# A change to a kernel

A Trainium2 kernel in raw Bass. Each change is traced through the code before it is run; then its result is given, and at the end why.

## The inputs

The reference program's inputs, by name, type and shape:

~~~text
L0_attn_a_h: float32 [8, 512, 128]
L0_attn_a_Wqvk: float32 [128, 384]
L0_attn_a_Wo: float32 [128, 128]
L0_attn_b_Wq: float32 [128, 128]
L0_attn_b_bq: float32 [128]
L0_attn_b_Wdown: float32 [128, 32]
L0_attn_b_bdown: float32 [32]
L0_attn_b_Wup: float32 [32, 256]
L0_attn_b_bup: float32 [256]
L0_attn_b_Wout: float32 [128, 128]
L0_attn_b_bout: float32 [128]
L0_ffn_gate_w: float32 [128, 24]
L0_ffn_gate_b: float32 [24]
L0_ffn_w1: float32 [24, 128, 512]
L0_ffn_b1: float32 [24, 512]
L0_ffn_w2: float32 [24, 512, 128]
L0_ffn_b2: float32 [24, 128]
~~~

## The kernel

This version passes the check below. Parts that the changes do not touch are left out, as marked.

~~~python
import math
from contextlib import ExitStack
import concourse.bass as bass
from concourse import mybir
F32 = mybir.dt.float32
BF16 = mybir.dt.bfloat16
I32 = mybir.dt.int32
ALU = mybir.AluOpType
ACT = mybir.ActivationFunctionType
AX = mybir.AxisListType
P = 128
D = 128
BATCH, SEQ = 8, 512
TILES = BATCH * SEQ // P
TPB = SEQ // P
H, HD = 16, 8
QUADS = H // 4
# ... lines 18 to 23 left out
QS_RING, KT_RING, V_RING = 4, 4, 12
RING = 2 * TPB
EPS = 1e-5
NEG = -1e30
SLOTS = 6
HEADW = 64
HALF = 64
K48 = SLOTS * HD
LATENT = 32
NE, FF = 24, 512
FC = FF // P
GT = 4
TOKENS = TILES * P
REGION = TOKENS + P
DUMMY = NE * REGION
ROW_W = D + 2
STEP = 8
ROW_TILES = STEP * -(-((2 * TOKENS - NE) // P + NE) // STEP)
# ... lines 42 to 44 left out
def hybrid_layer(nc, h, Wqvk, Wo, gate_w, gate_b, w1, w2pack, b1, b2, Wq, bq, Wdown, bdown, Wup, bup, Wout, bout, out):
    ctx = ExitStack()
    with ctx:
        def sb(name, shape, dt=F32):
            return ctx.enter_context(nc.sbuf_tensor(name, shape, dt))
        def ps(name, shape, dt=F32):
            return ctx.enter_context(nc.psum_tensor(name, shape, dt))
        def sem(name):
            return ctx.enter_context(nc.semaphore(name))
        X = sb("X", [P, TILES, D])
        NHALF = sb("NHALF", [P, GT])
        ONE = sb("ONE", [P, 1])
        IDF = sb("IDF", [P, P])
        IDB = sb("IDB", [P, P], BF16)
# ... lines 59 to 63 left out
        WO = sb("WO", [D, D])
# ... lines 65 to 73 left out
        V = sb("V", [P, V_RING, H, HD + 1])
# ... lines 75 to 78 left out
        OS = sb("OS", [P, 2, SEQ])
        RS = sb("RS", [P, 4 * TPB])
        WV = sb("WV", [P, TPB, D])
        WVT = sb("WVT", [D, TPB, P])
        XG = sb("XG", [P, 2, GT, 2, ROW_W])
        XGT = sb("XGT", [D, GT, P])
# ... lines 85 to 89 left out
        GW = sb("GW", [D, NE])
        GB = sb("GB", [P, NE])
        ONER = sb("ONER", [1, P])
        UT = sb("UT", [P, P], BF16)
        ONESB = sb("ONESB", [P, P], BF16)
        STAT = sb("STAT", [P, GT, 6])
        MEAN = sb("MEAN", [P, RING, 2])
        RSD = sb("RSD", [P, RING])
        SHIFT = sb("SHIFT", [P, RING])
        STG = sb("STG", [P, GT, 6])
        MEG = sb("MEG", [P, GT, 2])
        RSG = sb("RSG", [P, GT])
        SHG = sb("SHG", [P, GT])
        RSG1 = sb("RSG1", [P, GT])
# ... lines 104 to 108 left out
        MSK = sb("MSK", [P, GT, NE], BF16)
# ... lines 110 to 122 left out
        ERF = sb("ERF", [ROW_TILES, 2])
        EJ = sb("EJ", [1, ROW_TILES], I32)
        RJ = sb("RJ", [1, ROW_TILES], I32)
# ... lines 126 to 133 left out
        XIT = sb("XIT", [D, 2, P])
# ... lines 135 to 137 left out
        HT = QT[:, :, :, :, :].rearrange("p a g s t -> p (a g s t)").bitcast(F32).rearrange("p (a c t) -> p a c t", a=2, c=FC)
# ... lines 139 to 141 left out
        YC = in_keys.rearrange("p (a k t d) -> p a k t d", a=4, k=2, t=GT)
# ... lines 143 to 146 left out
        f_var = sem("f_var")
        f_pow = sem("f_pow")
        f_rstd = sem("f_rstd")
        r_stat = sem("r_stat")
        r_var = sem("r_var")
        r_g1 = sem("r_g1")
        r_g2 = sem("r_g2")
# ... lines 154 to 159 stand in the diff
        r_xT = sem("r_xT")
        r_xTc = sem("r_xTc")
        r_lg = sem("r_lg")
        r_link = sem("r_link")
        r_mask = sem("r_mask")
        r_top = sem("r_top")
# ... lines 166 to 189 left out
        f_yc = [[sem(f"f_yc{ph}{i}") for i in range(2 + 2 * ph)] for ph in range(2)]
        f_ysum = sem("f_ysum")
        f_done = sem("f_done")
# ... lines 193 to 195 left out
        GROUPS = TILES // GT
# ... lines 197 to 205 left out
        LT = sb("LT", [LATENT + 1, 2, P])
        QKR = in_keys[:, 0:16 * D].rearrange("p (a b h d) -> p a b h d", a=RING, b=2, h=H)
        VB = spent_qk[:, 0:8 * D].rearrange("p (a h d) -> p a h d", a=RING, h=H)
        PROD = weights[:, 8 * FF:16 * FF].rearrange("p (a h g d) -> p a h g d", a=2, h=H, g=H)
        ATT = spent_qk[:, 12 * D:16 * D].rearrange("p (a h g) -> p a h g", a=2, h=H)
# ... lines 211 to 217 stand in the diff
        b_w_in = sem("b_w_in")
        b_const = sem("b_const")
        b_xs = sem("b_xs")
        b_xsT = sem("b_xsT")
        b_xst = sem("b_xst")
        b_ql = sem("b_ql")
        b_lat = sem("b_lat")
        b_kv = sem("b_kv")
        b_qk = sem("b_qk")
        b_v = sem("b_v")
        b_prod = sem("b_prod")
        b_att = sem("b_att")
# ... lines 230 to 236 stand in the diff
        b_wvT = sem("b_wvT")
        b_wvt = sem("b_wvt")
        b_o = sem("b_o")
        b_x = sem("b_x")
        banks = [ps(f"bank{i}", [P, SEQ]) for i in range(8)]
# ... lines 242 to 246 left out
            n = math.prod(shape)
            x = psG[:, at:at + n]
            return x if len(shape) == 1 else x.rearrange("p (a b) -> p a b", a=shape[0])
        LG, CAND = choice(0, GT, NE), choice(9 * NE, GT, NE)
        O1H = [FIRST, choice(13 * NE, GT, NE)]
# ... lines 252 to 257 stand in the diff
        const_a = sem("const_a")
        const_ready = sem("const_ready")
        xn_done = sem("xn_done")
        xT_done = sem("xT_done")
        xT_copied = sem("xT_copied")
# ... lines 263 to 296 left out
        def wait(eng, semaphore, n):
            if not isinstance(n, int) or n > 0:
                eng.wait_ge(semaphore, n)
        def exists(T):
            return not isinstance(T, int) or 0 <= T < TILES
        def routed(n):
            return not isinstance(n, int) or 0 <= n < TILES // GT
# ... lines 304 to 343 left out
        def tiles_at(x, T, count=1):
            return x[:, bass.ds(T, count), :]
        def row_at(x, T):
            return x[:, bass.ds(T, 1), :].rearrange("p a d -> p (a d)")
        def group_stats(dve, n, T0, par, i):
            if i == 0:
                wait(dve, f_var, n)
            if i < 2:
                for t in range(2 * i, 2 * i + 2):
                    a = dve.bn_stats(STAT[:, t, :], row_at(X, T0 + t))
# ... lines 354 to 357 left out
            if i >= 2:
                a = dve.bn_aggr(MEAN[:, par * GT + i - 2, :], STAT[:, i - 2, :])
            if i == 5:
                a.then_inc(f_var, 1)
        def deviation(pool, n, stats, rsd, shift, var_done, power_done, done):
            pool.wait_ge(var_done, n + 1)
            pool.tensor_scalar(rsd, stats[:, :, 1], EPS, None, ALU.add).then_inc(power_done, 1)
            pool.tensor_scalar(shift, stats[:, :, 0], -1.0, None, ALU.mult).then_inc(power_done, 1)
            pool.wait_ge(power_done, n * 3 + 2)
            pool.tensor_tensor(rsd, rsd, NHALF[:, :], ALU.pow).then_inc(power_done, 1)
            pool.wait_ge(power_done, n * 3 + 3)
            pool.tensor_tensor(shift, shift, rsd, ALU.mult).then_inc(done, 1)
# ... lines 370 to 375 stand in the diff
            if i < 2:
                for t in range(2 * i, 2 * i + 2):
                    a = dve.bn_stats(STG[:, t, :], row_at(X, T0 + t))
                if i == 1:
                    a.then_inc(r_stat, 1)
            if i == 2:
                dve.wait_ge(r_stat, n + 1)
                wait(dve, r_xg, n)
            if i >= 2:
                a = dve.bn_aggr(MEG[:, i - 2, :], STG[:, i - 2, :])
            if i == 5:
                a.then_inc(r_var, 1)
        def route_deviation(pool, n):
            wait(pool, r_xg, n)
            deviation(pool, n, MEG, RSG[:, :], SHG[:, :], r_var, r_pow, r_rstd)
        def route_normalize(act, n, par, T0, t):
            if t == 0:
                wait(act, r_scat[par], 16 * GT * (n - par))
                act.wait_ge(r_rstd, n + 1)
            a = act.activation(XG[:, par, t, 0, 0:D], row_at(X, T0 + t), ACT.Identity, scale=RSG[:, t:t + 1],
                               bias=SHG[:, t:t + 1])
            if t == GT - 1:
                a.then_inc(r_xg, 1)
        def route_numbers(pool, n, par, T0):
            wait(pool, r_scat[par], 16 * GT * (n - par))
            pool.tensor_copy(XG_I[:, par, :, :, D + 1], tiles_at(DEST, T0, GT)).then_inc(r_number, 1)
        def route_transpose(pe, n, par):
            pe.wait_ge(r_xg, n + 1)
            wait(pe, r_pos, n)
            for t in range(GT):
                mm = pe.transpose(psG[:, t * P:(t + 1) * P], XG[:, par, t, 0, 0:D], IDF[:, :])
            mm.then_inc(r_xT, 1)
        def route_copy(act, n):
            act.wait_ge(r_xT, n + 1)
            act.activation(XGT[:, :, :], psG[:, :].rearrange("p (t c) -> p t c", t=GT), ACT.Copy).then_inc(r_xTc, 1)
        def route_second(act, n, par):
            act.wait_ge(r_xg, n + 1)
            act.activation(XG[:, par, :, 1, 0:D], XG[:, par, :, 0, 0:D], ACT.Copy).then_inc(r_xg2, 1)
        def route_logits(pe, n):
            pe.wait_ge(r_xTc, n + 1)
            for t in range(GT):
                mm = pe.matmul(psG[:, t * NE:(t + 1) * NE], XGT[:, t, :], GW[:, :], start=True, stop=True)
            mm.then_inc(r_lg, 1)
        def linker(dve, done, base):
            count = [0]
            def link(ins):
                count[0] += 1
                ins.then_inc(done, 1)
                dve.wait_ge(done, base + count[0])
# ... lines 425 to 429 left out
        def route_top(dve, n, i):
            k = 0 if i < 7 else 1
            wait(dve, r_link, R_LINKS * n + i)
            if i == 0:
                dve.wait_ge(r_lg, n + 1)
                a = dve.tensor_tensor(LG[:, :, :], psG[:, 0:GT * NE].rearrange("p (t e) -> p t e", e=NE), over_t(GB[:, :]), ALU.add)
            if i in (1, 7):
                a = dve.tensor_reduce(TOP[:, k, :], LG[:, :, :], AX.X, ALU.max)
            if i in (2, 8):
                a = dve.tensor_tensor(CAND[:, :, :], LG[:, :, :], over_e(TOP[:, k, :]), ALU.is_lt)
            if i in (3, 9):
                a = dve.scalar_tensor_tensor(CAND[:, :, :], CAND[:, :, :], float(NE), over_t(IOTA_E[:, :]), ALU.mult, ALU.add)
            if i in (4, 10):
                a = dve.tensor_reduce(IDX[:, :], CAND[:, :, :], AX.X, ALU.min)
            if i in (5, 11):
                a = dve.tensor_tensor(O1H[k][:, :, :], over_t(IOTA_E[:, :]), over_e(IDX[:, :]), ALU.is_equal)
            if i == 6:
                a = dve.scalar_tensor_tensor(LG[:, :, :], O1H[0][:, :, :], NEG, LG[:, :, :], ALU.mult, ALU.add)
            if i == 7:
                a = dve.tensor_reduce(TOP2, LG[:, :, :], AX.X, ALU.max)
            a.then_inc(r_link, 1)
            if i == 8:
                dve.tensor_tensor(TDIF[:, :], TOP2, TOP[:, 0, :], ALU.subtract).then_inc(r_top, 1)
            if i == 11:
                dve.wait_ge(r_link, R_LINKS * n + 12)
                dve.tensor_tensor(MSK[:, :, :], O1H[0][:, :, :], O1H[1][:, :, :], ALU.add).then_inc(r_mask, 1)
        def route_exp(act, n):
            act.wait_ge(r_top, n + 1)
            act.activation(EXPD[:, :], TDIF[:, :], ACT.Exp).then_inc(r_exp, 1)
        def route_ranks(pe, n):
            pe.wait_ge(r_mask, n + 1)
            for t in range(GT + 1):
                out_ = psG[:, (GT + t) * NE:(GT + t + 1) * NE]
                for b in range(t):
                    mm = pe.matmul(out_, ONESB[:, :], MSK[:, b, :], start=(b == 0), stop=(t == GT and b == t - 1))
                if t < GT:
                    mm = pe.matmul(out_, UT[:, :], MSK[:, t, :], start=(t == 0), stop=True)
            mm.then_inc(r_rank, 1)
        def route_rows(dve, n, par, i):
            wait(dve, r_link, R_LINKS * n + 12 + min(i, 3))
            if i == 0:
                dve.wait_ge(r_rank, n + 1)
                ranks = psG[:, GT * NE:2 * GT * NE].rearrange("p (t e) -> p t e", e=NE)
                dve.tensor_tensor(CAND[:, :, :], ranks, over_t(RUN[:, :]), ALU.add)
                dve.tensor_tensor(RANKS[:, :, :], ranks, over_t(RUN[:, :]), ALU.add).then_inc(r_link, 1)
                dve.wait_ge(r_exp, n + 1)
                dve.tensor_scalar(EXP1[:, :], EXPD[:, :], 1.0, None, ALU.add).then_inc(r_g1, 1)
            if i == 1:
                dve.tensor_tensor(RUN[:, :], RUN[:, :], psG[:, 2 * GT * NE:(2 * GT + 1) * NE], ALU.add)
                dve.tensor_tensor(O1H[0][:, :, :], O1H[0][:, :, :], CAND, ALU.mult)
                c = dve.tensor_tensor(O1H[1], O1H[1], RANKS[:, :, :], ALU.mult)
                c.then_inc(r_link, 1)
                dve.wait_ge(r_g1, n + 1)
                dve.reciprocal(XG[:, par, :, 0, D], EXP1[:, :]).then_inc(r_g2, 1)
            if i == 2:
                for k in range(2):
                    c = dve.tensor_reduce(POSF[:, :, k], O1H[k][:, :, :], AX.X, ALU.add)
                c.then_inc(r_link, 1)
                dve.wait_ge(r_g2, n + 1)
# ... lines 489 to 498 stand in the diff
                a = act.activation(row_at(X, T0 + t), row_at(X, T0 + t), ACT.Identity, scale=RSG1[:, t:t + 1], bias=SHG[:, t:t + 1])
            a.then_inc(r_xadd, 1)
        def route_keep(eng, n, par, T0):
            eng.tensor_tensor(tiles_at(X, T0, GT), tiles_at(X, T0, GT), XG[:, par, :, 0, 0:D], ALU.add).then_inc(r_xadd, 1)
        def route_settle(pool, n):
# ... lines 504 to 507 left out
        def route_send(pool, n, par, rows):
            for t, k in rows:
# ... lines 510 to 512 left out
        def expert_tables(dve, ph):
            link = linker(dve, e_link, E_LINKS * ph)
            dve.wait_ge(r_link, R_LINKS * GROUPS * (ph + 1))
            rows = slice(0, ROW_TILES)
            link(dve.tensor_tensor(CE[:, :], RUN[rows, :], RUN0[rows, :], ALU.subtract))
            dve.tensor_copy(PADR[:, :], RUN[0:1, :]).then_inc(e_pad, 1)
            link(dve.tensor_scalar(TI[:, :], CE[:, :], float(P - 1), None, ALU.add))
            link(dve.tensor_scalar(TI[:, :], TI[:, :], 7, None, ALU.arith_shift_right))
            link(dve.tensor_copy(TF[:, :], TI[:, :]))
            link(dve.tensor_tensor_scan(TEND[:, :], ONES_E[:, :], TF[:, :], 0.0, ALU.mult, ALU.add))
            link(dve.tensor_scalar(CMP[:, :], TEND[:, :], IOTA_J[:, :], None, ALU.is_le))
            dve.tensor_scalar(TF[:, :], TF[:, :], -float(P), float(REGION), ALU.mult, ALU.add)
            link(dve.tensor_reduce(ERF[:, 0:1], CMP[:, :], AX.X, ALU.add))
            link(dve.tensor_tensor(CMP[:, :], CMP[:, :], TF[:, :], ALU.mult))
            link(dve.tensor_reduce(ERF[:, 1:2], CMP[:, :], AX.X, ALU.add))
            dve.scalar_tensor_tensor(ERF[:, 1:2], IOTA_J[:, :], float(P), ERF[:, 1:2], ALU.mult, ALU.add).then_inc(e_flat, 1)
# ... lines 529 to 533 left out
        def numbers(eng, name, table, most, count=STEP):
            regs = [eng.alloc_register(f"{name}{u}") for u in range(count)]
            def read(j0):
                eng.load(regs, table[0:1, bass.ds(j0, count)])
                return [eng.snap(r, min_val=0, max_val=most) for r in regs]
            return read
        def over_rows(eng, body, head=None):
# ... lines 541 to 544 left out
            with eng.Fori(1, rounds - 1) as i:
# ... lines 546 to 556 left out
        def sent_before(eng, ph, j, u, back):
            if not (isinstance(j, int) and j < back and ph == 0):
                v = (u - back) % STEP
                eng.wait_ge(f_ys[v], per_buffer(ph, j - back, v, 1))
        def pad_rows(eng, ph, half):
            name = f"end{ph}{half}_"
            ends = numbers(eng, name, PADR, DUMMY - P, NE // 2)
            for r in ends(half * NE // 2):
                eng.dma_start(rows_in[bass.ds(r, P), :], PAD[:, :]).then_inc(e_padded, 16)
        def fetch(eng, ph, g, k):
            buffers = len(f_yc[ph])
            before = ph * GROUPS + max(g + 1 - buffers, 0)
            if before > 0:
                eng.wait_ge(f_done, before)
            eng.dma_start(YC[:, 4 - buffers + g % buffers, k, :, :],
                          rows_out_v[:, k, g * GT:(g + 1) * GT, :]).then_inc(f_yc[ph][g % buffers], 16)
        def experts_sp(sp, ph):
# ... lines 574 to 581 left out
            def load(j, u, first):
                sent_before(sp, ph, j, u, STEP)
                e, r = now["experts"][u], now["rows"][u]
                sp.dma_start(XI[:, u, :], rows_in[bass.ds(r, P), :]).then_inc(f_load[u], 16)
                sp.dma_start(W1[:, u, :], w1[bass.ds(e, 1), :, :].rearrange("a p n -> (a p) n")).then_inc(f_load[u], 16)
            experts, rows = numbers(sp, f"sp_expert{ph}_", EJ, NE - 1), numbers(sp, f"sp_row{ph}_", RJ, DUMMY)
            over_rows(sp, load, lambda j: {"experts": experts(j), "rows": rows(j)})
            def send_group(g):
                sp.wait_ge(f_done, GROUPS + g + 1)
                sp.dma_start(out_v[:, g * GT:(g + 1) * GT, :], X[:, g * GT:(g + 1) * GT, :]).then_inc(out_sent, 16)
# ... lines 592 to 602 left out
        def experts_pool(pool, ph):
            base = ph * ROW_TILES
            def body(j, u, first):
                pool.wait_ge(f_y, base + j + 1)
                wait(pool, e_settled, base + j)
                pool.tensor_tensor(SETTLE[:, 0:1], ONE[:, :], ONE[:, :], ALU.mult).then_inc(e_settled, 1)
# ... lines 609 to 612 left out
        def experts_act(act, ph):
# ... lines 614 to 619 left out
            def gelu(j, u, first):
                e = now["experts"][u]
                act.wait_ge(f_up, base + j + 1)
                for c in range(FC):
                    a = act.activation(HT[:, u % 2, c, :], psH[u % 2][:, c * P:(c + 1) * P], ACT.Gelu,
                                       bias=B1[:, bass.ds(e * FC + c, 1)])
# ... lines 626 to 633 left out
        def experts_pe(pe, ph):
            base = ph * ROW_TILES
            def turn(j, u, first):
                pe.wait_ge(f_load[u], per_buffer(ph, j, u, 2))
                pe.transpose(psXI[u % 2][:, 0:P], XI[:, u, 0:D], IDF[:, :]).then_inc(f_xiT, 1)
            def up(j, u, first):
                pe.wait_ge(f_xit, base + j + 1)
                for c in range(FC):
                    mm = pe.matmul(psH[u % 2][:, c * P:(c + 1) * P], W1[:, u, c * P:(c + 1) * P], XIT[:, u % 2, :],
                                   start=True, stop=True)
                mm.then_inc(f_up, 1)
            def down(j, u, first):
# ... lines 646 to 649 left out
                for c in range(FC):
                    mm = pe.matmul(psY[u % 2][:, 0:D], HT[:, u % 2, c, :],
                                   W2[:, bass.ds(e, 1), c * D:(c + 1) * D].rearrange("p a d -> p (a d)"),
                                   start=(c == 0), stop=(c == FC - 1))
                mm.then_inc(f_down, 1)
# ... lines 655 to 661 left out
            for i in range(2):
                mm = pe.matmul(psG[0:1, i * P:i * P + ROW_TILES], ERF[:, i:i + 1], IDF[0:ROW_TILES, 0:ROW_TILES],
                               start=True, stop=True)
            mm.then_inc(e_turned, 1)
# ... lines 666 to 671 left out
            over_rows(pe, body, lambda j: {"experts": experts(j)})
        def combine(eng, ph, g, par):
            n = ph * GROUPS + g
            x = tiles_at(X, GT * g, GT)
            buffers = len(f_yc[ph])
            y = YC[:, 4 - buffers + par]
            wait(eng, f_done, n)
            eng.wait_ge(f_yc[ph][par], (g - par) * (32 // buffers) + 32)
            eng.tensor_tensor(y[:, 0], y[:, 0], y[:, 1], ALU.add).then_inc(f_ysum, 1)
            eng.wait_ge(f_ysum, n + 1)
            eng.tensor_tensor(x, x, y[:, 0], ALU.add).then_inc(f_done, 1)
        def experts_dve(dve, ph):
            base = ph * ROW_TILES
            def xi_copy(j, u, first):
                dve.wait_ge(f_xiT, base + j + 1)
                dve.tensor_copy(XIT[:, u % 2, :], psXI[u % 2][:, 0:P]).then_inc(f_xit, 1)
            def gated(j, u, first):
                e = now["experts"][u]
                dve.wait_ge(f_down, base + j + 1)
                dve.tensor_tensor(YB[:, u % 2, :], psY[u % 2][:, 0:D], B2R[:, bass.ds(e * D, D)], ALU.add).then_inc(f_biased, 1)
                sent_before(dve, ph, j, u, 4)
                dve.wait_ge(f_biased, base + j + 1)
                dve.tensor_scalar(Y[:, u % 4, :], YB[:, u % 2, :], XI[:, u, D:D + 1], None, ALU.mult).then_inc(f_y, 1)
# ... lines 695 to 704 left out
            dve.wait_ge(r_xadd, GROUPS * (ph + 1))
# ... lines 706 to 713 left out
        def attb_pool(pool):
            def products(T, s):
                par, heads = s % 2, H // 4
                q, k = (QKR[:, s, i] for i in range(2))
                pool.wait_ge(b_qk, 2 * (T + 1))
                wait(pool, b_att, T - 1)
                for a in range(0, H, heads):
                    pool.tensor_tensor(PROD[:, par, a:a + heads], q[:, a:a + heads].unsqueeze(2).broadcast_to([P, heads, H, HD]),
                                       k.unsqueeze(1).broadcast_to([P, heads, H, HD]), ALU.mult).then_inc(b_prod, 1)
# ... lines 723 to 745 stand in the diff
                pe.wait_ge(b_xs, T + 1)
                wait(pe, b_v, T - 1)
                pe.transpose(psP[s % 2][:, 0:P], XS[:, s % 2, :], IDF[:, :]).then_inc(b_xsT, 1)
            def queries(T, s):
                ps_ = psP[s % 2]
# ... lines 751 to 757 left out
            def turn_out(T, s):
                pe.wait_ge(b_wv, T + 1)
                wait(pe, b_x, T)
                pe.transpose(psF[:, 0:P], BWV[:, s % 2, :], IDF[:, :]).then_inc(b_wvT, 1)
            def project_out(T, s):
                pe.wait_ge(b_wvt, T + 1)
                pe.matmul(psF[:, 0:D], BWVT[:, s % 2, :], BO_W[:, :], start=True, stop=False)
                pe.matmul(psF[:, 0:D], ONER[:, :], BO_B[:, :], start=False, stop=True).then_inc(b_o, 1)
            def total(T, s, half):
# ... lines 767 to 776 stand in the diff
                if exists(T - 1):
                    total(T - 1, (s - 1) % RING, 0)
                if exists(T + 3):
                    turn_in(T + 3, (s + 3) % RING)
                if exists(T - 2):
                    turn_out(T - 2, (s - 2) % RING)
                if s % GT == 1 and routed(g - 2):
# ... lines 784 to 786 left out
                if exists(T + 3):
                    queries(T + 3, (s + 3) % RING)
                if exists(T - 1):
                    total(T - 1, (s - 1) % RING, 1)
                if exists(T + 3):
# ... lines 792 to 797 stand in the diff
                act.wait_ge(b_xsT, T + 1)
                act.activation(XST[:, s % 2, :], psP[s % 2][:, 0:P], ACT.Copy).then_inc(b_xst, 1)
            def latents(T, s):
                act.wait_ge(b_ql, T + 1)
                act.activation(LT[0:LATENT, s % 2, :], psP[s % 2][0:LATENT, D:D + P], ACT.Identity, bias=BD_B[:, :]).then_inc(b_lat, 1)
            def copies(T, s):
                ps_ = psP[s % 2]
                kv = ps_[:, 2 * D:4 * D].rearrange("p (h c) -> p h c", h=H)
                act.wait_ge(b_kv, T + 1)
                wait(act, b_prod, 4 * (T - 7))
                act.activation(QKR[:, s, 0], ps_[:, 0:D].rearrange("p (h c) -> p h c", h=H), ACT.Copy, scale=float(HD) ** -0.5).then_inc(b_qk, 1)
                act.activation(QKR[:, s, 1], kv[:, :, 0:HD], ACT.Copy).then_inc(b_qk, 1)
                wait(act, b_p2, T - 7)
                act.activation(VB[:, s], kv[:, :, HD:2 * HD], ACT.Copy).then_inc(b_v, 1)
            def normalize(T, s, g):
                if s % GT == 0:
                    act.wait_ge(f_rstd, GROUPS + g + 1)
                act.activation(XS[:, s % 2, :], row_at(X, T), ACT.Identity, scale=RSD[:, s:s + 1],
# ... lines 816 to 826 stand in the diff
                if s % GT == 2 and routed(g - 2):
                    keep_scaled(act, GROUPS + g - 2, GT * (g - 2))
                if exists(T):
                    exps(T, s)
                if exists(T + 2):
# ... lines 832 to 834 left out
                if exists(T - 2):
                    act.wait_ge(b_wvT, T - 1)
                    act.activation(BWVT[:, s % 2, :], psF[:, 0:P], ACT.Copy).then_inc(b_wvt, 1)
                if s % GT == 1 and routed(g - 2):
                    route_copy(act, GROUPS + g - 2)
                if exists(T + 3):
                    latents(T + 3, (s + 3) % RING)
                if exists(T + 4):
                    normalize(T + 4, (s + 4) % RING, g + 1)
                if s % GT == 0 and routed(g - 2):
                    for t in range(GT):
# ... lines 846 to 851 stand in the diff
            def tile_at(x, T):
                return x[:, bass.ds(T, 1), :].rearrange("p a d -> p (a d)")
            def slot(T, s, g):
                V = (s - 1) % RING
                if exists(T):
# ... lines 857 to 864 stand in the diff
                if exists(T - 3):
                    dve.wait_ge(b_o, T - 2)
# ... lines 867 to 882 stand in the diff
                    wait(dve, b_wvT, T - 3)
                    dve.tensor_tensor(BWV[:, s % 2, :].rearrange("p (h d) -> p h d", h=H),
                                      psS[s % 2][:, 0:D].rearrange("p (h d) -> p h d", h=H),
                                      ARS[:, s % 2, :].unsqueeze(2).broadcast_to([P, H, HD]), ALU.mult).then_inc(b_wv, 1)
                if s % GT == 0 and routed(g - 3):
                    for i in range(4):
                        route_rows(dve, GROUPS + g - 3, (g - 3) % 2, i)
                if s % GT == 1 and 1 <= g + 2 < GROUPS:
# ... lines 891 to 905 stand in the diff
            combine(dve, 0, 0, 0)
# ... lines 907 to 912 stand in the diff
        def _(sp):
            for b in range(BATCH):
                sp.dma_start(X[:, b * TPB:(b + 1) * TPB, :], h_v[:, b * TPB:(b + 1) * TPB, :]).then_inc(x_in[b], 16)
            sp.dma_start(WQ[:, :], Wqvk).then_inc(w_in, 16)
            sp.dma_start(WO[:, :], Wo).then_inc(w_in, 16)
# ... lines 918 to 927 left out
        def split_parts(pool, u):
            q, k = (QK[:, u // QUADS % 2, i, u % QUADS].rearrange("p t (h d) -> p (t h) d", d=HD) for i in range(2))
            qs, ks = (m[:, :, 0:K48].rearrange("p h (c d) -> p h c d", c=SLOTS) for m in (QS[:, u % QS_RING], KS[:, u % 2]))
            rq, rk = (R1[:, i, :].rearrange("p (h d) -> p h d", h=H) for i in range(2))
            def spread(x, n):
                return x.unsqueeze(2).broadcast_to([P, H, n, HD])
            def ones(n):
                return ONE[:, :].unsqueeze(2).unsqueeze(3).broadcast_to([P, H, n, HD])
# ... lines 936 to 938 left out
            pool.tensor_tensor(qs[:, :, 0:3, :], spread(q, 3), ones(3), ALU.mult).then_inc(hi_done, 1)
            pool.tensor_tensor(ks[:, :, 2:5, :], spread(k, 3), ones(3), ALU.mult).then_inc(hi_done, 1)
# ... lines 941 to 944 left out
            pool.tensor_tensor(qs[:, :, 3:6:2, :], spread(rq, 2), ones(2), ALU.mult).then_inc(mid_done, 1)
            pool.tensor_tensor(ks[:, :, 0:6:5, :], spread(rk, 2), ones(2), ALU.mult).then_inc(mid_done, 1)
# ... lines 947 to 949 left out
        def normalize(pool, T):
            r = T % RING
            if T % GT == 0:
                pool.wait_ge(f_rstd, T // GT + 1)
            wait(pool, xT_done, T)
            pool.tensor_scalar(XN[:, :], row_at(X, T), MEAN[:, r, 0:1], RSD[:, r:r + 1], ALU.subtract,
                               ALU.mult).then_inc(xn_done, 1)
        @block.gpsimd
        def _(pool):
            pool.memset(NHALF[:, :], -0.5).then_inc(const_a, 1)
            pool.memset(ONE[:, :], 1.0).then_inc(const_a, 1)
            pool.memset(IDF[:, :], 0.0).then_inc(const_a, 1)
# ... lines 962 to 970 left out
            for m in (IDF, IDB):
# ... lines 972 to 978 left out
            halves = (slice(0, HALF), slice(HALF, P))
            pool.wait_ge(const_ready, count[0])
            for rows in halves:
                mark(RA[rows, :], HALF, ALU.is_ge, NEG, 0, -1, 1)
                mark(RB[rows, :], HALF, ALU.is_ge, NEG, 0, 1, -1)
                for half in range(2):
                    mark(LA[rows, half, :], P, ALU.not_equal, 1.0, HALF * half, -1, 1)
                    mark(LB[rows, half, :], P, ALU.not_equal, 1.0, HALF * half, -1, 1)
# ... lines 987 to 992 left out
            for rows in halves:
                mark(RA[rows, :], HALF, ALU.not_equal, NEG, 1 - HALF, 0, 1)
                mark(LA[rows, 1, 0:HALF], HALF, ALU.not_equal, 1.0, 1 - HALF, 0, 1)
                mark(RB[rows, :], HALF, ALU.not_equal, NEG, 0, 0, 1)
                mark(LB[rows, 0, HALF:P], HALF, ALU.not_equal, 1.0, 0, 0, 1)
            pool.wait_ge(const_ready, count[0])
            ffn_consts_pool(pool)
            for u in range(-AHEAD - 1, UNITS + 10):
                if unit(u + SPLIT_AHEAD):
                    split_parts(pool, u + SPLIT_AHEAD)
                for g in range(GROUPS):
                    if u == 4 * g + 7:
                        route_deviation(pool, g)
                    if u == max(4 * g - 8, -AHEAD - 1):
                        group_deviation(pool, g, g % 2)
                if exists(u + AHEAD + 1):
                    normalize(pool, u + AHEAD + 1)
                for g in range(GROUPS):
                    if u == 4 * g + 8:
                        route_numbers(pool, g, g % 2, GT * g)
# ... lines 1013 to 1022 left out
        def _(pe):
            def rows_of(j):
                return slice(HEADW * (j % 2), HEADW * (j % 2) + HEADW)
            def x_transpose(T):
# ... lines 1027 to 1031 left out
                pe.transpose(psM[:, 0:P], XN[:, :], IDF[:, :]).then_inc(xT_done, 1)
# ... lines 1033 to 1035 left out
            def transposes(src, done):
                for g in range(2):
                    for t in range(TPB):
                        mm = pe.transpose(psT[:, g, t, :], src[:, 4 * t + 2 * g:4 * t + 2 * g + 2, :], IDB[:, :])
                mm.then_inc(done, 1)
# ... lines 1041 to 1052 left out
            def mask(diagonals, rows, left, right, m, done):
                for half in range(2):
                    mm = pe.matmul(diagonals[:, :, HALF * half:HALF * half + HALF], left[rows, half, :],
                                   right[rows, :].unsqueeze(1).broadcast_to([HALF, m, HALF]), start=False,
                                   stop=(half == 1), skip_group_check=True)
                mm.then_inc(done, 1)
            def scoresA(n, u, k):
# ... lines 1060 to 1069 left out
                for i, (j, t, at) in enumerate(parts):
                    rows = slice(HEADW * (j % 2), HEADW * (j % 2) + K48)
                    pe.matmul(bank[:, at:at + (t + 1) * P], QT[rows, u % 2, j // 2, t, :],
                              KT[rows, u % KT_RING, j // 2, 0:t + 1, :], start=(i == 0), stop=False, skip_group_check=True)
                mask(diagonals, rows_of(k), LA, RA, diagonals.shape[1], scoresA_done)
            def scoresB(m, u, k):
# ... lines 1076 to 1085 left out
                for i, (j, t, at) in enumerate(parts):
                    rows = slice(HEADW * (j % 2), HEADW * (j % 2) + K48 + 2)
                    pe.matmul(bank[:, at:at + (TPB - t) * P], KT[rows, u % KT_RING, j // 2, t, :],
                              QT2[rows, u % 2, j // 2, t:TPB, :], start=(i == 0), stop=False, skip_group_check=True)
                mask(diagonals, rows_of(k), LB, RB, diagonals.shape[1], scoresB_done)
            def pv(u, piece):
# ... lines 1092 to 1096 left out
                for t, q0, q1 in (((0, 0, 256),), ((0, 256, 512),), ((1, 128, 512),), ((3, 384, 512), (2, 256, 512)))[piece]:
                    for j in range(4):
# ... lines 1099 to 1106 left out
                        mm = pe.matmul(psO[32 * j:32 * j + HD + 1, q0:q1], V[:, (T0 + t) % V_RING, 4 * (u % QUADS) + j, :], p_,
                                       start=(piece == 0), stop=(t == 2), skip_group_check=True)
                if piece == 3:
                    mm.then_inc(pv_done, 1)
            def o_transposes(u):
# ... lines 1112 to 1115 left out
                for t in range(TPB):
                    mm = pe.transpose(psM[:, t * P:(t + 1) * P], OS[:, u % 2, t * P:(t + 1) * P], IDF[:, :])
                mm.then_inc(oT_done, 1)
            def wv_transposes(b):
                pe.wait_ge(wv_done, QUADS * (b + 1))
                for t in range(TPB):
                    mm = pe.transpose(psM[:, t * P:(t + 1) * P], WV[:, t, :], IDF[:, :])
                mm.then_inc(wvT_done, 1)
            def out_project(b):
                pe.wait_ge(wvT_copied, b + 1)
                for t in range(TPB):
                    mm = pe.matmul(psM[:, t * P:(t + 1) * P], WVT[:, t, :], WO[:, :], start=True, stop=True)
                mm.then_inc(wo_done, 1)
# ... lines 1129 to 1169 left out
            pe.wait_ge(b_x, TILES)
            experts_pe(pe, 1)
        @block.scalar
        def _(act):
            def xT_copy(T):
                act.wait_ge(xT_done, T + 1)
                act.activation(XT[:, :], psM[:, 0:P], ACT.Copy).then_inc(xT_copied, 1)
            def qkv_copy(T):
# ... lines 1178 to 1180 left out
                act.activation(QK[:, b % 2, :, :, T % TPB, :],
                               psM[:, :].rearrange("p (i q c) -> p i q c", i=4, q=QUADS)[:, 0:3:2], ACT.Copy).then_inc(qk_copied, 1)
                act.activation(V[:, T % V_RING, :, 0:HD], psM[:, D:2 * D].rearrange("p (h d) -> p h d", h=H),
                               ACT.Copy).then_inc(v_copied, 1)
            def qT_copy(u):
                act.wait_ge(qT_done, u + 1)
                act.activation(QT[:, u % 2], psT, ACT.Copy).then_inc(qT_copied, 1)
            def kT_copy(u):
                act.wait_ge(kT_done, u + 1)
                act.activation(KT[:, u % KT_RING], psT, ACT.Copy).then_inc(kT_copied, 1)
            def exps(m, u, k):
# ... lines 1192 to 1194 left out
                act.activation(PT[:, m % PT_SLOTS, :], psB[m % 2][:, :], ACT.Exp, scale=float(D) ** -0.5).then_inc(exp_done, 1)
            def o_copy(u):
                act.wait_ge(pv_done, u + 1)
                wait(act, oT_done, u - 1)
                act.activation(OS[:, u % 2, :], psO[:, :], ACT.Copy).then_inc(o_copied, 1)
            def wvT_copy(b):
                act.wait_ge(wvT_done, b + 1)
                act.activation(WVT[:, :, :], psM[:, :].rearrange("p (t c) -> p t c", t=TPB), ACT.Copy).then_inc(wvT_copied, 1)
# ... lines 1203 to 1232 left out
        def _(dve):
# ... lines 1234 to 1236 left out
            def maxes(n, u, k):
                bank, par = psA[n % 2], u % 2
                dve.wait_ge(scoresA_done, n + 1)
                if k < 4:
                    a = dve.tensor_reduce(NM[:, par, 3, k:k + 1], bank[:, :], AX.X, ALU.max, negate=True)
                elif k < 8:
                    a = dve.tensor_reduce(PX[:, par, k - 4, :], bank[:, :].rearrange("p (m t) -> p m t", m=4), AX.X, ALU.max)
                else:
                    a = dve.tensor_reduce(NM[:, par, 1, k - 8:4:2], bank[:, :].rearrange("p (m t) -> p m t", m=2), AX.X, ALU.max,
                                          negate=True)
                a.then_inc(max_done, 1)
            def m_parts(u):
# ... lines 1249 to 1251 left out
                dve.tensor_reduce(NM[:, par, 2, :], PX[:, par, :, 0:3], AX.X, ALU.max, negate=True)
                dve.tensor_reduce(NM[:, par, 0, :], PX[:, par, :, 3:4], AX.X, ALU.max, negate=True).then_inc(nm_done, 1)
                dve.wait_ge(nm_done, u + 1)
                dve.wait_ge(qT_done, u + 1)
                dve.tensor_reduce(qs[:, :, K48], m.unsqueeze(2), AX.X, ALU.max).then_inc(m_hi_done, 1)
                dve.wait_ge(m_hi_done, 2 * u + 1)
                dve.tensor_reduce(NMH[:, par].rearrange("p t h -> p (t h)"), qs[:, :, K48:K48 + 1], AX.X, ALU.max,
                                  negate=True).then_inc(m_hi_done, 1)
                dve.wait_ge(m_hi_done, 2 * u + 2)
                with nc.allow_low_precision(reason="the rest of the maximum behind its first bf16 part"):
                    dve.tensor_reduce(qs[:, :, K48 + 1], NMP[:, par].rearrange("p i t h -> p (t h) i"), AX.X,
                                      ALU.add).then_inc(m_done, 1)
            def weigh(u):
# ... lines 1265 to 1268 left out
                dve.reciprocal(rs, o[:, :, :, HD]).then_inc(rs_done, 1)
# ... lines 1270 to 1272 left out
                dve.tensor_tensor(WV[:, :, 32 * q:32 * q + 32].rearrange("p t (j d) -> p t j d", j=4), o[:, :, :, 0:HD],
                                  rs.unsqueeze(3).broadcast_to([P, TPB, 4, HD]), ALU.mult).then_inc(wv_done, 1)
            def add_attention(b):
                dve.wait_ge(wo_done, b + 1)
                dve.tensor_tensor(tiles_at(X, TPB * b, TPB), tiles_at(X, TPB * b, TPB),
                                  psM[:, :].rearrange("p (t c) -> p t c", t=TPB), ALU.add).then_inc(x1_done, 1)
            def slot(n, u, k):
# ... lines 1280 to 1289 left out
                for g in range(2, GROUPS):
                    j = n - STEPS * (4 * g - 9)
                    if j in LN_J:
                        if j == 2:
                            dve.wait_ge(x_in[g], 16)
                        if j == 5:
                            dve.wait_ge(f_rstd, g - 1)
                            dve.wait_ge(xn_done, GT * (g - 1))
                        group_stats(dve, g, GT * g, g % 2, LN_J[j])
                for g, j in routes(n):
                    if j in STATS_J:
                        if j == 5:
                            dve.wait_ge(x1_done, g + 1)
                        route_stats(dve, g, GT * g, STATS_J[j])
                    if j in TOP_J:
                        route_top(dve, g, TOP_J[j])
# ... lines 1306 to 1308 left out
            dve.memset(V[:, :, :, HD], 1.0).then_inc(const_v, 1)
# ... lines 1310 to 1325 left out
            for g in range(GROUPS):
                combine(dve, 1, g, g % len(f_yc[1]))
_OUTS = [((BATCH, SEQ, D), 'float32')]
def kernel(**inputs):
# ... lines 1330 to 1359 left out
    for i, (shape, dtype) in enumerate(_OUTS):
# ... lines 1361 to 1365 left out
~~~

## The check

Each version is built for the chip and then run in the instruction-level simulator with its race detector on. The run must end, and the outputs must be finite and agree with the reference within bounds. A version can fail by a data race, a semaphore race, a deadlock, NaN or inf, wrong values, a read of memory that it has not written, or a refusal by the build. The simulator fills memory that was never written with NaN and refuses most reads of bytes that still belong to an earlier tile. The race detector takes semaphore waits and drains, with what follows from them, as order. Queue order serves between TensorE's matmuls and transposes, except in the row-tile case below; on another engine it does not order a compute instruction's write after an earlier compute instruction's read, whatever the distance. It also counts as data races, when nothing orders them, two engines on one PSUM bank and 32-partition quadrant, reads included; two matmuls from different row tiles of one tiling mode into one bank and quadrant; and two Pool instructions in which different Q7 cores both read or both write the same 16 partitions, the cores being counted from each operand's start partition. A wait on an engine's compute instruction covers its earlier compute instructions. Most reads of SBUF or PSUM bytes last written under another tensor's name are refused, padding included.

## Change 1, to the kernel above

~~~diff
--- before.py
+++ after.py
@@ -154,6 +154,10 @@
         r_pow = sem("r_pow")
         r_rstd = sem("r_rstd")
         r_more = sem("r_more")
+        f_eps = sem("f_eps")
+        r_eps = sem("r_eps")
+        bf_pow = sem("bf_pow")
+        br_pow = sem("br_pow")
         r_xg = sem("r_xg")
         r_xg2 = sem("r_xg2")
         r_xadd = sem("r_xadd")
@@ -211,7 +215,7 @@
         AMX = sb("AMX", [P, 2, H])
         spent_qs = QS[:, :, :, :].rearrange("p r t c -> p (r t c)").bitcast(F32)
         PROD2 = [x.rearrange("p (g h d) -> p g h d", g=H, h=H) for x in (weights[:, 16 * FF:20 * FF], spent_qs)]
-        ASUM = sb("ASUM", [P, H])
+        ASUM = sb("ASUM", [P, 2, H])
         ARS = sb("ARS", [P, 2, H])
         BWV = spent_o[:, 4 * D:6 * D].rearrange("p (a d) -> p a d", a=2)
         BWVT = spent_o[:, 6 * D:8 * D].rearrange("p (a t) -> p a t", a=2)
@@ -230,7 +234,6 @@
         b_max = sem("b_max")
         b_ex = sem("b_ex")
         b_p2 = sem("b_p2")
-        b_red2 = sem("b_red2")
         b_sum = sem("b_sum")
         b_rs = sem("b_rs")
         b_wv = sem("b_wv")
@@ -252,6 +255,7 @@
         TOP2, IDX, POSF = choice(17 * NE, GT), choice(GT * NE, GT), choice(GT * NE, GT, 2)
         psXI, psH, psY = banks[0:2], banks[2:4], banks[4:6]
         psP, psF, psS = banks[0:2], banks[2], banks[4:6]
+        psY2 = psS[1][:, :].rearrange("p (t d) -> p t d", t=GT)
         EX = [banks[i][:, 0:H * H].rearrange("p (h g) -> p h g", h=H) for i in (3, 6)]
         x_in = [sem(f"x_in{b}") for b in range(BATCH)]
         w_in = sem("w_in")
@@ -370,6 +374,21 @@
         def group_deviation(pool, n, par):
             group = slice(par * GT, (par + 1) * GT)
             deviation(pool, n, MEAN[:, group, :], RSD[:, group], SHIFT[:, group], f_var, f_pow, f_rstd)
+        def add_eps(dve, n, stats, var_done, done):
+            dve.wait_ge(var_done, n + 1)
+            dve.tensor_scalar(stats[:, :, 0], stats[:, :, 0], -1.0, None, ALU.mult)
+            dve.tensor_scalar(stats[:, :, 1], stats[:, :, 1], EPS, None, ALU.add).then_inc(done, 1)
+        def power(pool, n, stats, rsd, shift, eps_done, power_done, done):
+            pool.wait_ge(eps_done, n - GROUPS + 1)
+            pool.tensor_tensor(rsd, stats[:, :, 1], NHALF[:, :], ALU.pow).then_inc(power_done, 1)
+            pool.wait_ge(power_done, n - GROUPS + 1)
+            pool.tensor_tensor(shift, stats[:, :, 0], rsd, ALU.mult).then_inc(done, 1)
+        def group_power(pool, n, par):
+            group = slice(par * GT, (par + 1) * GT)
+            power(pool, n, MEAN[:, group, :], RSD[:, group], SHIFT[:, group], f_eps, bf_pow, f_rstd)
+        def route_power(pool, n):
+            wait(pool, r_xg, n)
+            power(pool, n, MEG, RSG[:, :], SHG[:, :], r_eps, br_pow, r_rstd)
         def route_stats(dve, n, T0, i):
             if i == 0:
                 wait(dve, r_var, n)
@@ -489,10 +508,10 @@
                 dve.tensor_tensor(XG[:, par, :, 1, D], EXPD[:, :], XG[:, par, :, 0, D], ALU.mult).then_inc(r_gate, 1)
             if i == 3:
                 dve.tensor_copy(POS[:, par, :, :], POSF[:, :, :]).then_inc(r_pos, 1)
-        def keep_more(pool, n):
-            wait(pool, r_xadd, n)
-            pool.wait_ge(r_rstd, n + 1)
-            pool.tensor_scalar(RSG1[:, :], RSG[:, :], 1.0, None, ALU.add).then_inc(r_more, 1)
+        def keep_more(dve, n):
+            wait(dve, r_xadd, n)
+            dve.wait_ge(r_rstd, n + 1)
+            dve.tensor_scalar(RSG1[:, :], RSG[:, :], 1.0, None, ALU.add).then_inc(r_more, 1)
         def keep_scaled(act, n, T0):
             act.wait_ge(r_more, n - GROUPS + 1)
             for t in range(GT):
@@ -723,23 +742,18 @@
             def slot(T, s, g):
                 if exists(T + 1):
                     products(T + 1, (s + 1) % RING)
-                if s % GT == 0:
-                    if 1 <= g + 1 < GROUPS:
-                        group_deviation(pool, GROUPS + g + 1, (g + 1) % 2)
-                    if routed(g - 2):
-                        route_numbers(pool, GROUPS + g - 2, g % 2, GT * (g - 2))
-                    if 2 <= g + 2 < GROUPS:
-                        combine(pool, 0, g + 2, g % 2)
+                if s % GT == 0 and 1 <= g + 1 < GROUPS:
+                    group_power(pool, GROUPS + g + 1, (g + 1) % 2)
+                if s % GT == 3 and routed(g - 1):
+                    route_power(pool, GROUPS + g - 1)
+                if s % GT == 0 and routed(g - 2):
+                    route_numbers(pool, GROUPS + g - 2, g % 2, GT * (g - 2))
                 if s % GT == 1 and routed(g - 3):
                     route_settle(pool, GROUPS + g - 3)
-                if s % GT == 3 and routed(g - 1):
-                    wait(pool, r_xadd, GROUPS + g - 1)
-                    route_deviation(pool, GROUPS + g - 1)
-                    keep_more(pool, GROUPS + g - 1)
                 if s % GT > 0 and routed(g - 3):
                     rows = (((0, 0), (0, 1), (1, 0)), ((1, 1), (2, 0), (2, 1)), ((3, 0), (3, 1)))[s % GT - 1]
                     route_send(pool, GROUPS + g - 3, (g - 3) % 2, rows)
-            group_deviation(pool, GROUPS, 0)
+            group_power(pool, GROUPS, 0)
             over_eights(slot)
         def attb_pe(pe):
             def turn_in(T, s):
@@ -767,10 +781,19 @@
                 if half == 0:
                     pe.wait_ge(b_p2, T + 1)
                     wait(pe, b_wv, T - 1)
+                    if s % GT == 3 and T // GT + 3 < GROUPS:
+                        pe.wait_ge(f_done, T // GT + 4)
                 for v in range(half * H // 2, (half + 1) * H // 2):
                     mm = pe.matmul(psS[s % 2][:, 0:D], IDF[:, :], PROD2[s % 2][:, v, :, :], start=(v == 0), stop=(v == H - 1))
                 if half == 1:
                     mm.then_inc(b_sum, 1)
+            def gather(m, T):
+                y = YC[:, 2 + m % 2]
+                pe.wait_ge(f_yc[0][m % 2], (m - m % 2) * 16 + 32)
+                wait(pe, b_wv, T - 1)
+                for i, rows in enumerate((y[:, 0], y[:, 1], tiles_at(X, GT * m, GT))):
+                    mm = pe.matmul(psY2, IDF[:, :], rows, start=(i == 0), stop=(i == 2))
+                mm.then_inc(f_ysum, 1)
             def slot(T, s, g):
                 if s % GT == 0 and routed(g - 3):
                     route_ranks(pe, GROUPS + g - 3)
@@ -792,6 +815,8 @@
                     keys(T + 3, (s + 3) % RING)
                 if s % GT == 1 and routed(g - 2):
                     route_logits(pe, GROUPS + g - 2)
+                if s % GT == 3 and 2 <= g + 3 < GROUPS:
+                    gather(g + 3, T)
             over_eights(slot)
         def attb_act(act):
             def turned_in(T, s):
@@ -816,11 +841,16 @@
                                bias=SHIFT[:, s:s + 1]).then_inc(b_xs, 1)
             def exps(T, s):
                 act.wait_ge(b_max, T + 1)
-                wait(act, b_red2, T - 1)
+                wait(act, b_rs, T - 1)
                 wait(act, b_p2, T - 1)
                 for h in range(H):
-                    a = act.activation(EX[s % 2][:, h, :], ATT[:, s % 2, h, :], ACT.Exp, bias=AMX[:, s % 2, h:h + 1])
+                    a = act.activation(EX[s % 2][:, h, :], ATT[:, s % 2, h, :], ACT.Exp, bias=AMX[:, s % 2, h:h + 1],
+                                       accum_out=ASUM[:, s % 2, h:h + 1])
                 a.then_inc(b_ex, 1)
+            def gathered(m):
+                act.wait_ge(f_ysum, m + 1)
+                act.wait_ge(f_done, m)
+                act.activation(tiles_at(X, GT * m, GT), psY2, ACT.Copy).then_inc(f_done, 1)
             def slot(T, s, g):
                 if s % GT == 0 and routed(g - 3):
                     route_exp(act, GROUPS + g - 3)
@@ -846,6 +876,8 @@
                         route_normalize(act, GROUPS + g - 2, g % 2, GT * (g - 2), t)
                 if s % GT == 1 and routed(g - 2):
                     route_second(act, GROUPS + g - 2, g % 2)
+                if s % GT == 3 and 2 <= g + 3 < GROUPS:
+                    gathered(g + 3)
             normalize(0, 0, 0)
             over_eights(slot)
         def attb_dve(dve):
@@ -857,8 +889,6 @@
                     dve.wait_ge(b_prod, 4 * (T + 1))
                     wait(dve, b_ex, T - 1)
                     dve.tensor_reduce(ATT[:, s % 2], PROD[:, s % 2], AX.X, ALU.add).then_inc(b_att, 1)
-                if s % GT == 2 and routed(g - 2):
-                    route_top(dve, GROUPS + g - 2, 0)
                 if exists(T):
                     dve.wait_ge(b_att, T + 1)
                     dve.tensor_reduce(AMX[:, s % 2, :], ATT[:, s % 2], AX.X, ALU.max, negate=True).then_inc(b_max, 1)
@@ -867,16 +897,12 @@
                     dve.tensor_tensor(tile_at(X, T - 3), tile_at(X, T - 3), psF[:, 0:D], ALU.add).then_inc(b_x, 1)
                 if exists(T - 1):
                     dve.wait_ge(b_ex, T)
-                    dve.tensor_reduce(ASUM[:, :], EX[V % 2], AX.X, ALU.add).then_inc(b_red2, 1)
                     wait(dve, b_sum, T - 2)
                     dve.tensor_tensor(PROD2[V % 2],
                                       EX[V % 2].rearrange("p h g -> p g h").unsqueeze(3).broadcast_to([P, H, H, HD]),
                                       VB[:, V].unsqueeze(2).broadcast_to([P, H, H, HD]), ALU.mult).then_inc(b_p2, 1)
-                    dve.wait_ge(b_red2, T)
                     wait(dve, b_wv, T - 2)
-                    dve.reciprocal(ARS[:, V % 2, :], ASUM[:, :]).then_inc(b_rs, 1)
-                if s % GT == 2 and routed(g - 2):
-                    route_top(dve, GROUPS + g - 2, 1)
+                    dve.reciprocal(ARS[:, V % 2, :], ASUM[:, V % 2, :]).then_inc(b_rs, 1)
                 if exists(T - 2):
                     dve.wait_ge(b_sum, T - 1)
                     dve.wait_ge(b_rs, T - 1)
@@ -891,15 +917,23 @@
                     if g + 2 == 1:
                         combine(dve, 0, 1, 1)
                     dve.wait_ge(f_done, g + 3)
+                    dve.wait_ge(b_xs, max(GT * (g + 1), 0))
                     for i in range(6):
                         group_stats(dve, GROUPS + g + 2, GT * (g + 2), g % 2, i)
+                    add_eps(dve, GROUPS + g + 2, MEAN[:, g % 2 * GT:g % 2 * GT + GT, :], f_var, f_eps)
+                if s % GT == 1 and routed(g - 1):
+                    dve.wait_ge(b_x, GT * (g - 1) + 2)
+                    route_stats(dve, GROUPS + g - 1, GT * (g - 1), 0)
                 if s % GT == 2 and routed(g - 2):
-                    for i in range(2, 6):
+                    for i in range(6):
                         route_top(dve, GROUPS + g - 2, i)
                 if s % GT == 2 and routed(g - 1):
                     dve.wait_ge(b_x, GT * g)
-                    for i in range(6):
+                    for i in range(1, 6):
                         route_stats(dve, GROUPS + g - 1, GT * (g - 1), i)
+                    add_eps(dve, GROUPS + g - 1, MEG, r_var, r_eps)
+                if s % GT == 0 and routed(g - 2):
+                    keep_more(dve, GROUPS + g - 2)
                 if s % GT == 3 and routed(g - 2):
                     for i in range(6, 12):
                         route_top(dve, GROUPS + g - 2, i)
@@ -907,6 +941,7 @@
             dve.wait_ge(f_done, 1)
             for i in range(6):
                 group_stats(dve, GROUPS, 0, 0, i)
+            add_eps(dve, GROUPS, MEAN[:, 0:GT, :], f_var, f_eps)
             over_eights(slot)
             dve.wait_ge(b_x, TILES)
         @block.sync
~~~

### Trace

1. The hunks in order.
- Semaphores f_eps, r_eps, bf_pow, br_pow are added.
- ASUM becomes [P, 2, H]; b_red2 goes; psY2 is a view of psS[1], which is banks[5].
- add_eps (DVE) scales and shifts MEAN or MEG in place. power, group_power and route_power (Pool) write RSD/SHIFT or RSG/SHG.
- keep_more moves from Pool to DVE.
- Pool slot: combine for groups 2 to 7 is removed, as is `wait(pool, r_xadd, GROUPS + g - 1)`.
- PE: total gains a wait on f_done; gather(m, T) is new and increments f_ysum.
- ACT: exps gets accum_out and waits b_rs; gathered(m) writes X and increments f_done.
- DVE: the ASUM reduction is removed, route_top pieces are regrouped, route_stats is split, and a b_xs wait and add_eps are added.

2. Softmax sums. ACT writes ASUM[:, s % 2] for tile T after `wait(act, b_rs, T - 1)`, so tiles up to T-2 have had their reciprocal read. That is the last user of the same half. DVE reads ASUM[:, V % 2] for tile T-1 after `dve.wait_ge(b_ex, T)`, and b_ex sits on the last of 16 activations, which covers the earlier ones. EX is still held by b_p2 ≥ T-1. An accumulator output along the free dimension is something ScalarE offers. ARS keeps its `wait(dve, b_wv, T - 2)`. Closed.

3. Statistics of the attention input. add_eps waits f_var ≥ n+1, and its second instruction increments f_eps, covering the first. The first call has n = GROUPS, giving f_eps = 1; power waits n - GROUPS + 1 = 1. For n = GROUPS+1 both are 2. Could bn_aggr overwrite MEAN while Pool reads group g in the same half? `dve.wait_ge(b_xs, max(GT * (g + 1), 0))` means that ACT has normalized group g, hence f_rstd came, hence Pool finished. That line also covers RSD and SHIFT.

4. PSUM bank 5. Gather runs at T = 4g+3, m = g+3. Tile T-2 (odd) was the last in psS[1]; `wait(pe, b_wv, T - 1)` says that DVE read it. ACT reads psY2 after f_ysum; total(T) then waits f_done ≥ T//4 + 4 = m+1. For T = -1, m = 2, no total(-1) exists, and the next write to bank 5 is total(1), tile s = 1, with no added wait. It waits b_p2 ≥ 2. DVE issues that product in slot 2, after slot 1's `dve.wait_ge(f_done, g + 3)` = 3. Bank 5 is ordered there too. The output is 4 × 128 fp32 = 2 KiB, exactly one bank; both operands are fp32 in SBUF.

5. YC slots. y = YC[:, 2 + m % 2] matches 4 - buffers + par with buffers = 2. For m = 2 the wait is f_yc[0][0] ≥ 64; for m = 3, f_yc[0][1] ≥ 64. Those equal the old formula. A fetch of g waits f_done ≥ g-1, and f_done comes from gathered, after the matmuls. Closed.

6. Who increments f_ysum, and in what order? combine(dve,0,0,0) makes it 1. combine(dve,0,1,1), in DVE slot T = -3, does `.then_inc(f_ysum, 1)`, then `eng.wait_ge(f_ysum, n + 1)` = 2. gather(2, -1) on PE increments it as well. The removed Pool combine(2) began with `wait(eng, f_done, n)`, f_done ≥ 2, which put its increment after combine(1). Gather has no f_done wait; gathered has one, but on ACT, after PE's increment.

7. Does another wait order gather(2) after combine(1)? f_yc[0][0] ≥ 64 needs fetch(2), whose `before` is 2+1-2 = 1: f_done ≥ 1, only combine(0). `wait(pe, b_wv, -2)` waits for nothing. In slots -3 to -1 PE has turn_in(0..2), needing b_xs up to 3, with queries, keys and ACT's copies. b_xs needs f_rstd ≥ GROUPS+1, from Pool's group_power(GROUPS) and DVE's add_eps(GROUPS), which DVE issues before the loop and so before combine(1). ACT's normalize, latents and copies for tiles 0 to 2 name no later DVE signal in the printed lines; the body of queries and keys is partly left out. No total runs before tile 0.

8. So with f_ysum = 1 after combine(0), PE may bring it to 2 while DVE's first add of combine(1) is unfinished. DVE's wait for 2 is then met by PE's increment, and the second add could read y[:, 0] half written. The two increments are unordered whatever the timing in a run. For m = 3 the fetch waits f_done ≥ 2, so later groups are behind combine(1).

9. Routing power. The dropped r_xadd wait guarded SHG: keep_scaled(n-1) on ACT reads SHG in slot 4g+2, and route_power(n) writes it in Pool slot 4g+3. In a middle trip, products(T+1 = 4g+4) waits b_qk ≥ 2(4g+5), which ACT reaches in slot 4g+2 at the copies for T+2, after keep_scaled. At the end, g = 8, T = 35: products(36) does not exist. route_power(15) waits r_xg ≥ 15 (ACT slot 32) and r_eps ≥ 8 (DVE slot 34, behind b_x ≥ 32 and route_top, so ACT slot 33). keep_scaled(14) is in ACT slot 34, and nothing printed puts it before Pool's SHG write. This is a likely data race, late in the kernel.

10. The remaining moves. keep_more(n) on DVE in slot 4g waits r_xadd n and r_rstd n+1, after which RSG is stable until r_eps of the next group. Split route_stats: i = 0 waits b_x ≥ 4(g-1)+2 for its two tiles, and i = 1 waits b_x ≥ 4g. MEG is rewritten only after r_xg n, which follows Pool's read. These close.

11. Two faults stand. The f_ysum one is met first, around slot -3 to -1: two engines' unordered increments with a DVE wait that either can meet. The SHG overwrite comes only near slot 35. The forecast is a semaphore race on f_ysum, with a data race as the next candidate.

Verdict before the run: it fails with a semaphore race (chance of passing: 6 in 100).

### Result

The version failed with a semaphore race.

~~~text
SemaphoreRace: PE (I-9452) increments semaphore 172:f_ysum from 2 to 3 and is not ordered after DVE (I-18002)'s wait for it >= 2, which can be met by DVE (I-18000) (incremented it to 2) and also by this update: on hardware the wait may pass after either.
~~~

## Trying a fix

Steps 6 to 8 found it: PE I-9452 is gather(2) raising f_ysum to 3, DVE I-18000 and I-18002 are combine(1)'s first add and wait. gather must wait f_done ≥ m itself. Step 9's SHG overwrite needs the dropped r_xadd wait back in route_power.

~~~diff
--- before.py
+++ after.py
@@ -389,4 +389,5 @@
         def route_power(pool, n):
             wait(pool, r_xg, n)
+            wait(pool, r_xadd, n)
             power(pool, n, MEG, RSG[:, :], SHG[:, :], r_eps, br_pow, r_rstd)
         def route_stats(dve, n, T0, i):
@@ -790,4 +791,5 @@
             def gather(m, T):
                 y = YC[:, 2 + m % 2]
+                pe.wait_ge(f_done, m)
                 pe.wait_ge(f_yc[0][m % 2], (m - m % 2) * 16 + 32)
                 wait(pe, b_wv, T - 1)
~~~

f_done ≥ 2 comes from combine(1)'s second add, which follows the DVE wait, so gather(2)'s increment is ordered after it. Later groups wait for gathered(m-1), four ACT slots earlier, so no cycle appears. r_xadd ≥ n is met by keep_scaled(n-1) in ACT slot 4g+2, or by phase 0 for n = 8, as in the passing kernel. The risk left is a hidden fault in the left-out lines. Chance of passing: 82 in 100.

The patched version passed the check.

The run confirms that the version with both added waits passes; it was not run on a chip. `pe.wait_ge(f_done, m)` cures the race. It gives up only the overlap of `gather(2)` with `combine(1)`, since later groups were already behind `f_done`. No message showed the SHG overwrite, and neither hunk was tested alone, so the need for `wait(pool, r_xadd, n)` rests on the code.

## Why change 1 failed

The rule: an increment that a wait did not count, but that could also meet it, is safe only if it is ordered after that wait or after the increments that the wait counted. Before the change `wait(eng, f_done, n)` in Pool's `combine` supplied that order.

A chip could be harmed (not run): an early PE increment releases DVE's second add while its first is unfinished. The Trainium skill's VectorE page says that the DRAIN does not make a same-engine read after write safe, so stale `y[:, 0]` could enter `X`.

The trace in hindsight. The forecast of a semaphore race on `f_ysum` was right. Steps 6 to 8 decided it: the semaphore has two writers, and fetch 2 needs only `f_done` ≥ 1. The message shows the order 2 then 3, the mirror of step 8's order, with the same ambiguity.

Step 11 is false in "comes only near slot 35": the SHG gap already opens at Pool slot 31. There g = 7 and `products(32)` does not exist, while `keep_scaled` for 13 is in ACT slot 30 and the printed waits of `route_power` for 14 reach only ACT slot 29.

That second fault is likely, not run to a message. The patched version closes it with `wait(pool, r_xadd, n)`.

Step 7's `queries` and `keys`, and step 9's place for `copies`, rest on left-out lines.

To carry over. When part of a step moves to another engine but keeps incrementing a shared semaphore, check that the new engine's increment is ordered after every wait for a lower count, or after the increments which that wait counted, including a wait that the removed block's own waits had kept ahead of it.
